# A change to a kernel

A Trainium2 kernel in Tile. Each change is traced through the code before it is run; then its result is given, and at the end why.

## The inputs

From the reference program:

~~~python
kernel_name = 'mk_gnn_resnorm_d2_gnn_r16_d9120f'
def setup_inputs(seed: int=0):
    np.random.seed(seed)
    _w = jnp.asarray
    def _rec_inputs():
        import jax
        import jax.numpy as jnp
        _gk = jax.random.key(seed)
        x = -0.0003713 + 1 * jax.random.normal(jax.random.fold_in(_gk, 1), (6250, 256), jnp.float32)
        src = jax.random.randint(jax.random.fold_in(_gk, 2), (100000,), 0, 6250, jnp.int32)
        dst = jnp.minimum((6250 * jax.random.uniform(jax.random.fold_in(_gk, 3), (100000,)) ** 2.0).astype(jnp.int32), 99999)
        _o = jnp.argsort(dst, stable=True)
        src = src[_o]
        dst = dst[_o]
        edge_type_8 = jax.random.randint(jax.random.fold_in(_gk, 12), (100000,), 0, 8, jnp.int32)
        return (x, src, dst, edge_type_8)
    x, src, dst, edge_type_8 = _rec_inputs()
    def _L0_gnn_setup():
        import jax, jax.numpy as jnp
        import numpy as np
        N, E, D, R, L = (3125, 15625, 256, 8, 3)
        key = jax.random.key(seed)
        k = jax.random.split(key, 7)
        scale = 1.0 / np.sqrt(D)
        x = jax.random.normal(k[0], (N, D), dtype=jnp.float32)
        edge_index = jax.random.randint(k[1], (2, E), 0, N, dtype=jnp.int64)
        edge_type = jax.random.randint(k[2], (E,), 0, R, dtype=jnp.int64)
        W_rel = jax.random.normal(k[3], (L, R, D, D), dtype=jnp.float32) * scale
        W_root = jax.random.normal(k[4], (L, D, D), dtype=jnp.float32) * scale
        bias = jax.random.normal(k[5], (L, D), dtype=jnp.float32) * 0.02
        return {'x': x, 'edge_index': edge_index, 'edge_type': edge_type, 'W_rel': W_rel, 'W_root': W_root, 'bias': bias}
    _L0_gnn_all = _L0_gnn_setup()
    _L0_gnn_in = {k: v for k, v in _L0_gnn_all.items() if k in ('W_rel', 'W_root', 'bias')}
    del _L0_gnn_all
    def _L1_gnn_setup():
        import jax, jax.numpy as jnp
        import numpy as np
        N, IN_CH, HEADS, OUT_CH, E = (3125, 256, 4, 64, 50000)
        key = jax.random.key(seed)
        k1, k2, k3, k4, k5 = jax.random.split(key, 5)
        x = jax.random.normal(k1, (N, IN_CH), dtype=jnp.float32)
        edge_index = jax.random.randint(k2, (2, E), 0, N, dtype=jnp.int64)
        bw = float(np.sqrt(6.0 / (IN_CH + HEADS * OUT_CH)))
        ba = float(np.sqrt(6.0 / (HEADS + OUT_CH)))
        weight = jax.random.uniform(k3, (IN_CH, HEADS * OUT_CH), jnp.float32, -bw, bw)
        attn_l = jax.random.uniform(k4, (HEADS, OUT_CH), jnp.float32, -ba, ba)
        attn_r = jax.random.uniform(k5, (HEADS, OUT_CH), jnp.float32, -ba, ba)
        return {'x': x, 'edge_index': edge_index, 'weight': weight, 'attn_l': attn_l, 'attn_r': attn_r}
    _L1_gnn_all = _L1_gnn_setup()
    _L1_gnn_in = {k: v for k, v in _L1_gnn_all.items() if k in ('weight', 'attn_l', 'attn_r')}
    del _L1_gnn_all
    return {'x': x, 'src': src, 'dst': dst, 'edge_type_8': edge_type_8, 'L0_gnn_W_rel': _L0_gnn_in['W_rel'], 'L0_gnn_W_root': _L0_gnn_in['W_root'], 'L0_gnn_bias': _L0_gnn_in['bias'], 'L1_gnn_weight': _L1_gnn_in['weight'], 'L1_gnn_attn_l': _L1_gnn_in['attn_l'], 'L1_gnn_attn_r': _L1_gnn_in['attn_r']}
~~~

## The kernel

This version passes the check below. Parts that the changes do not touch are left out, as marked.

~~~python
import math
from contextlib import ExitStack
from itertools import chain
import concourse.bass as bass
import concourse.tile as tile
from concourse import bass_isa, mybir
from concourse.bass import ds
from concourse.masks import make_identity
from concourse._compat import with_exitstack
F32 = mybir.dt.float32
I32 = mybir.dt.int32
BF16 = mybir.dt.bfloat16
# ... lines 13 to 18 left out
PSUM = bass.MemoryType.PSUM
# ... lines 20 to 24 left out
GT = 4
NS = (4, 3)
PAD = 32
MARGIN = 800
CHUNK = 64
HOTS = (128, 192, 192)
FIRST = 32
SELS = 6
LOWS = 3
NEAR = 450
DB = 32
PREP_AT = 151
PIECE = 6
WB = 32
# ... lines 39 to 45 stand in the diff
class Plan:
    def __init__(self, N, E, R):
        self.N, self.E = N, E
        self.NT = (N + P - 1) // P
        self.T = (E + P - 1) // P
        self.CH = (self.T + P - 1) // P
        self.W = []
        for c in range(self.CH * P // WB):
            f = min(1.0, (c + 1) * WB * P / E)
            step = 2.0 * N * f / E
            self.W.append(min(PAD, math.ceil(P * step + 5 * math.sqrt(P) * step + 2)))
        self.WMAX = max(self.W)
        self.THS = [self.skipped(h) for h in HOTS]
        self.TH = min(self.THS)
        self.bands = []
        for c in range(max(HOTS) // CHUNK):
            a, b = (E * math.sqrt(n * CHUNK / N) for n in (c, c + 1))
            self.bands.append((max(0, math.floor((a - NEAR - P) / P)),
                               math.ceil((b + NEAR + P) / P)))
        self.TC = self.bands[-1][1]
        self.K1 = self.TC + -self.TC % GT
        mid = (self.T + self.TH) // 2
        self.TM = min(range(mid - 16, mid + 16),
                      key=lambda t: (len(self.shared(t)), abs(t - mid)))
# ... lines 70 to 73 left out
    def skipped(self, hot):
        t = 0
        while self.hot_high(t) < hot - 0.01:
            t += 1
        return t - t % GT
    def order(self, th):
        g = [list(range(k, min(k + GT, self.T))) for k in range(th, self.T, GT)][::-1]
        a = [[t for t in k if t >= self.TM] for k in g if k[-1] >= self.TM]
        b = [[t for t in k if t < self.TM] for k in g if k[0] < self.TM]
        n = max(1, len(b) - LEAD)
        seq, k = [], 0
        for i, g in enumerate(b):
            while k < len(a) and k * n <= i * len(a):
                seq.append((0, a[k]))
                k += 1
            seq.append((1, g))
# ... lines 90 to 118 left out
):
    nc = tc.nc
    N, D = x.shape
    E = src.shape[0]
    L, R = w_rel.shape[0], w_rel.shape[1]
    H, DH = attn_l.shape
    KC = D // P
    pl = Plan(N, E, R)
    NT, T, CH, WMAX = pl.NT, pl.T, pl.CH, pl.WMAX
    LAST = N - (NT - 1) * P
    assert R * WMAX * KC <= 512 and E >= NT * P and NT <= P and NT % GT <= 1
    const = ctx.enter_context(tc.tile_pool(name="const", bufs=1))
    dram = ctx.enter_context(tc.tile_pool(name="dram", bufs=1, space=DRAM))
    xs = [x] + [dram.tile([N, D], F32, name=f"x{l}") for l in range(1, L)]
    xb = [dram.tile([N, 3 * D], BF16, name="xb0")] + [dram.tile([N, 3 * D], BF16, name=f"xb{l}") for l in range(1, L)]
    flag = const.tile([1, 1], I32, name="flag")
    fast(tc, const, pl, x, xs, xb, src, dst, edge_type, w_rel, w_root, bias, weight,
# ... lines 136 to 139 left out
def fast(tc, const, pl, x, xs, xb, src, dst, edge_type, w_rel, w_root, bias, weight,
         attn_l, attn_r, out, flag):
    nc = tc.nc
    N, D = x.shape
    E = src.shape[0]
    L, R = w_rel.shape[0], w_rel.shape[1]
    H, DH = attn_l.shape
    KC = D // P
    NT, T, CH, WMAX = pl.NT, pl.T, pl.CH, pl.WMAX
    KR = KC * R
    with ExitStack() as top:
        tab = top.enter_context(tc.tile_pool(name="tab", bufs=1))
        ident = tab.tile([P, P], F32, name="ident")
        idx = tab.tile([P, CH * P], I32, name="idx")
        key = tab.tile([P, CH * P], BF16, name="key")
        pos = tab.tile([1, CH * P], I32, name="pos")
        iota_p = tab.tile([P, 1], F32, name="iota_p")
        eps = tab.tile([P, 1], F32, name="eps")
        bias_b = tab.tile([P, L, D], F32, name="bias_b")
        w1x = tab.tile([P, KC, D + 2 * H], F32, name="w1x")
        altab = tab.tile([P, NT, H], F32, name="altab")
# ... lines 161 to 165 left out
        A = tab.tile([P, NT, CHUNK * R], U8, name="A")
        psi = top.enter_context(tc.tile_pool(name="psi", bufs=1, space=PSUM))
        iota = psi.tile([P, max(R * WMAX, NT * R)], F32, name="iota")
        hd = tab.tile([P, pl.TC], F32, name="hd")
        key1 = tab.tile([P, pl.K1 - pl.THS[-1]], BF16, name="key1")
        iota16 = tab.tile([P, NT * R], F16, name="iota16")
        dram = top.enter_context(tc.tile_pool(name="lanes", bufs=1, space=DRAM))
        lane = dram.tile([NT * P], I32, name="lane")
        edges = dram.tile([2 * P * P], I32, name="edges")
        cnts = [dram.tile([P, NT * CHUNK * R], U8, name=f"cnts{c}")
                for c in range(max(HOTS) // CHUNK)]
        with tc.tile_pool(name="ps_p", bufs=2, space=PSUM) as ps_p:
            tables(tc, pl, ps_p, src, dst, edge_type, ident, idx, key, pos, iota, iota_p,
                   lane, edges, hd, key1, iota16, hif, dt, flag, R, H)
        y = dram.tile([NT * P, D], F32, name="y")
        with ExitStack() as s:
            wp = s.enter_context(tc.tile_pool(name="wp", bufs=1))
            sp = s.enter_context(tc.tile_pool(name="sp", bufs=1))
            xp = s.enter_context(tc.tile_pool(name="xp", bufs=3))
            hp = s.enter_context(tc.tile_pool(name="hp", bufs=1))
            ps_w = s.enter_context(tc.tile_pool(name="ps_w", bufs=4, space=PSUM))
            ps_d = s.enter_context(tc.tile_pool(name="ps_d", bufs=1, space=PSUM))
            ps_h = s.enter_context(tc.tile_pool(name="ps_h", bufs=2, space=PSUM))
            mp = s.enter_context(tc.tile_pool(name="mp", bufs=7))
            op = s.enter_context(tc.tile_pool(name="op", bufs=AHEAD + 2))
            S = [sp.tile([P, KR, n * P + PAD], F32, name=f"S{f}") for f, n in enumerate(NS)]
            keep = {}
            hold = {j: sp.tile([P, D], F32, name=f"hold{j}") for j in sorted(pl.shared(pl.TM))}
            nc.vector.memset(eps, EPS)
            for t in S:
                nc.scalar.memzero(t)
            nc.sync.dma_start(bias_b, bias.rearrange("l d -> (l d)").partition_broadcast(P))
            fold_weights(tc, mp, w1x, weight, attn_l, attn_r)
            def load_w(l):
                q = nc.sync if l else nc.scalar
                wr = wp.tile([P, KC, R, D], F32, name="wr")
                wo = wp.tile([P, KC, D], F32, name="wo")
                for k in range(KC):
                    q.dma_start(
                        wr[:, k], w_rel[l, :, k * P:(k + 1) * P, :].rearrange("r p e -> p r e"))
# ... lines 206 to 213 stand in the diff
                        for j in pl.reach(g):
                            ready[f, j] = i
                    if (1, 0) not in ready:
# ... lines 217 to 223 stand in the diff
            attention(tc, pl, opn, A, al3, ga, hif, dt, yT0, iota, ident, eps, w1x, altab, y, out, H)
def tables(tc, pl, ps_t, src, dst, edge_type, ident, idx, key, pos, iota, iota_p, lane, edges, hd,
           key1, iota16, hif, dt, flag, R, H):
    nc = tc.nc
    E, NT, T, CH, WMAX = pl.E, pl.NT, pl.T, pl.CH, pl.WMAX
    TF = E // P
    with tc.tile_pool(name="prep", bufs=1) as prep:
        make_identity(nc, ident)
        row = prep.tile([P, iota.shape[1]], F32, name="row")
        nc.gpsimd.iota(row, pattern=[[1, iota.shape[1]]], base=0, channel_multiplier=0,
                       allow_small_or_imprecise_dtypes=True)
        nc.gpsimd.iota(iota_p, pattern=[[0, 1]], base=0, channel_multiplier=1,
                       allow_small_or_imprecise_dtypes=True)
        tn = prep.tile([P, CH], F32, name="tn")
        nc.gpsimd.iota(tn, pattern=[[P, CH]], base=0, channel_multiplier=1,
                       allow_small_or_imprecise_dtypes=True)
        nc.scalar.copy(iota, row)
        nc.scalar.copy(iota16, row[:, :NT * R])
        raw, flt = [], []
        for i, (a, eng) in enumerate(((src, nc.sync), (dst, nc.scalar), (edge_type, nc.sync))):
            r = prep.tile([P, CH, P], I32, name=f"raw{i}")
# ... lines 245 to 256 left out
            raw.append(r)
            flt.append(prep.tile([P, CH, P], F32, name=f"flt{i}"))
        sf, df, tf = flt
        parts = [(max(0, CH - 2), CH)]
        while parts[-1][0]:
            parts.append((max(0, parts[-1][0] - 4), parts[-1][0]))
        def turned(o, f, c0, c1):
            pt = ps_t.tile([P, 4 * P], F32, name="pt")
            for c in range(c0, c1):
                nc.tensor.transpose(pt[:, (c - c0) * P:(c - c0 + 1) * P], f[:, c], ident)
            nc.vector.tensor_copy(o[:, c0 * P:c1 * P], pt[:, :(c1 - c0) * P])
        for c0, c1 in parts:
            nc.vector.tensor_copy(sf[:, c0:c1], raw[0][:, c0:c1])
            turned(idx, sf, c0, c1)
        wm = prep.tile([P, CH], F32, name="wm")
# ... lines 272 to 274 left out
        wn = prep.tile([P, CH], F32, name="wn")
        nc.vector.tensor_scalar(wn, wm, 1.0, None, op0=ALU.add)
        lim = float(pl.N) / float(E) ** 2
        most = prep.tile([P, CH], F32, name="most")
# ... lines 279 to 282 left out
        least = prep.tile([P, CH], F32, name="least")
# ... lines 284 to 288 left out
        lo = prep.tile([P, CH], F32, name="lo")
        hi = prep.tile([P, CH], F32, name="hi")
        posf = prep.tile([P, CH], F32, name="posf")
        qt = prep.tile([P, CH], F32, name="qt")
        at = prep.tile([P, CH], F32, name="at")
# ... lines 294 to 299 left out
        def place(o, c0, c1):
# ... lines 301 to 305 left out
            if m0 < m1 and c0 <= m0 < c1:
                up = prep.tile([P, 1], F32, name="up")
# ... lines 308 to 349 left out
        hi_i = prep.tile([P, 2, P], I32, name="hi_i")
        pk = prep.tile([P, 2, P], F32, name="pk")
        pl_f = prep.tile([P, 2, P], F32, name="pl_f")
        tail = prep.tile([P, 2, P], F32, name="tail")
        lane_f = prep.tile([P, 2, P], F32, name="lane_f")
        s2 = raw[0][:, :2]
        nc.vector.tensor_scalar(tail, s2, float(NT // GT * GT * P) - 0.5, None, op0=ALU.is_gt)
# ... lines 357 to 366 left out
        nc.vector.scalar_tensor_tensor(pk, pl_f, float(R * GT), pk, op0=ALU.mult, op1=ALU.add)
        nc.vector.tensor_scalar(hi_i, s2, GT - 1, None, op0=ALU.bitwise_and)
# ... lines 369 to 371 left out
        nc.vector.scalar_tensor_tensor(pk, pl_f, float(R), pk, op0=ALU.mult, op1=ALU.add)
# ... lines 373 to 376 left out
        if TF < T:
            nc.vector.memset(key[:P - (E - TF * P), T - 1:T], -1.0)
        lane_i = prep.tile([P, P], I32, name="lane_i")
# ... lines 380 to 382 left out
        a = prep.tile([P, CH], F32, name="a")
        b = prep.tile([P, CH], F32, name="b")
        bad = prep.tile([P, CH], F32, name="bad")
# ... lines 386 to 395 left out
        for h in sorted(set(HOTS)):
# ... lines 397 to 400 left out
        for c, (t0, t1) in enumerate(pl.bands):
            if t0:
                nc.vector.tensor_scalar(a, hi, float(c * CHUNK) - 0.5, None, op0=ALU.is_gt)
# ... lines 404 to 406 left out
            nc.vector.tensor_scalar(a, lo, float((c + 1) * CHUNK) - 0.5, None, op0=ALU.is_lt)
# ... lines 408 to 412 left out
        tot = prep.tile([P, 1], F32, name="tot")
        one = prep.tile([P, P], F32, name="one")
# ... lines 415 to 419 left out
def fold_weights(tc, mp, w1x, weight, attn_l, attn_r):
    nc = tc.nc
    D = weight.shape[0]
    H, DH = attn_l.shape
    KC = D // P
    nc.sync.dma_start(w1x[:, :, :D], weight.rearrange("(k p) e -> p k e", p=P))
    for i, a in enumerate((attn_r, attn_l)):
        t = mp.tile([P, GT, 3 * D], BF16, name="msg").rearrange("p q d -> p (q d)").bitcast(
            F32)[:, :GT * D].rearrange("p (q d) -> p q d", d=D)
        ab, pr = t[:, 0], t[:, 1:1 + KC]
        nc.sync.dma_start(ab, a.rearrange("h d -> (h d)").partition_broadcast(P))
        nc.vector.tensor_tensor(pr, w1x[:, :, :D], ab.unsqueeze(1).to_broadcast([P, KC, D]),
                                ALU.mult)
        for k in range(KC):
# ... lines 434 to 445 stand in the diff
    table = xs[l]
    TH, HOT = pl.THS[l], HOTS[l]
    early_ones = A.rearrange("p j s -> p (j s)").bitcast(F32)
# ... lines 449 to 454 stand in the diff
    def onehot(i):
        g = groups[i][1]
        w = R * pl.W[g[0] // WB]
        if split(i):
            oh = op.tile([P, GT, R * pl.WMAX], BF16, name="oh")
        else:
            n = GT * R * pl.WMAX
            oh = early_ones[:, i % 6 * n:(i % 6 + 1) * n].rearrange("p (q w) -> p q w", q=GT)
        kk = key[:, g[0]:g[-1] + 1]
        if HOT == HOTS[-1] and g[-1] < pl.K1:
            kk = key1[:, g[0] - TH:g[-1] + 1 - TH]
        nc.vector.tensor_tensor(
            oh[:, :len(g), :w], iota[:, :w].unsqueeze(1).to_broadcast([P, len(g), w]),
            kk.unsqueeze(2).to_broadcast([P, len(g), w]), ALU.is_equal)
        return oh
    def places(i):
        f, g = groups[i]
        _, v = nc.values_load_multi_w_load_instructions(
            pos[0:1, g[0]:g[-1] + 1], engines=[DVE], min_val=0, max_val=NS[f] * P - 1,
            skip_runtime_bounds_check_because="a remainder of the ring's size")
        return v
    def gather(i):
        g = groups[i][1]
        msg = mp.tile([P, GT, 3 * D], BF16, name="msg")
        assert l or built or not split(i)
        if not split(i):
            msg = msg.rearrange("p q d -> p (q d)").bitcast(F32)[:, :GT * D].rearrange(
                "p (q d) -> p q d", d=D)
        for q, t in enumerate(g):
            nc.gpsimd.indirect_dma_start(
                out=msg[:, q, :], out_offset=None, in_=xb[l] if split(i) else table,
                in_offset=bass.IndirectOffsetOnAxis(ap=idx[:, t:t + 1], axis=0))
        return msg
    def windows(i, msg, oh):
# ... lines 489 to 493 left out
        for n, (q, t) in enumerate(reversed(list(enumerate(g)))):
            if n % nb == 0:
                pb = ps_w.tile([P, 512], F32, name="pw")
# ... lines 497 to 503 left out
            res.append((q, t, pw))
        return res
    def add(i, wins, vals):
        f, g = groups[i]
        n = NS[f]
        W = pl.W[g[0] // WB]
        for q, t, pw in wins:
            a, b = pl.touched(t)
            o = S[f][:, :, ds(vals[q], W)]
            ins = nc.vector.tensor_tensor(
                o, o, pw.rearrange("p (a b) -> p a b", b=W), ALU.add)
            for j in done[f][-n:] + going[f]:
                assert j > b or j == 0 < a
                if all((j - m) % n for m in range(a, b + 1)):
                    tc.declare_no_dep(ins.ins, group=f"used{l}_{f}_{j}",
                                      reason="the window lies in other node tiles of the ring")
            for h, j in ready:
                assert (h != f or j <= b or j in done[f]
                        or j % n not in [m % n for m in range(a, b + 1)])
    def load_rows(j):
        n = rows(j)
        t = xp.tile([P, D], F32, name="xin", bufs=3)
        if n < P:
            nc.vector.memset(t, 0.0)
        nc.sync.dma_start(t[:n], table[j * P:j * P + n, :])
        return t
    xres = {}
    def load_residual(j):
        n = rows(j)
        t = xres[j] = xp.tile([P, D], F32, name="xres", tag="xres", bufs=2)
        if n < P:
            nc.vector.memset(t, 0.0)
        nc.sync.dma_start(t[:n], x[j * P:j * P + n, :])
    def turn(t, xT=None):
        pt = ps_w.tile([P, 512], F32, name="pw")
        for k in range(KC):
            nc.tensor.transpose(pt[:, k * P:(k + 1) * P], t[:, k * P:(k + 1) * P], ident)
        if xT is None:
            xT = xp.tile([P, KC, P], F32, name="xT", bufs=4)
        nc.scalar.copy(xT.rearrange("p k n -> p (k n)"), pt[:, :D])
        return xT
    def fold(f, j):
        n = NS[f]
        if j % n == 0 and j:
            nc.vector.tensor_tensor(S[f][:, :, :PAD], S[f][:, :, :PAD], S[f][:, :, n * P:],
                                    ALU.add)
            nc.vector.memset(S[f][:, :, n * P:], 0.0)
    def cols(f, j):
        at = (j % NS[f]) * P
# ... lines 553 to 559 stand in the diff
            yield
        for k in range(KC):
            for r in range(R):
                i = nc.tensor.matmul(pd[:, :D], s[:, k * R + r], wr[:, k, r],
                                     start=(xT is None and k == r == 0), stop=(k == KC - 1 and r == R - 1))
                tc.add_to_no_dep_group(f"used{l}_{f}_{j}", i.ins)
                if k < KC - 1 or r < R - 1:
                    yield
# ... lines 568 to 574 stand in the diff
        i = nc.scalar.memzero(cols(f, j))
        tc.add_to_no_dep_group(f"used{l}_{f}_{j}", i.ins)
    def finish(f, j, pd):
        n = rows(j)
        if f == 1 and j in late:
            nc.vector.tensor_copy(hold[j], pd[:, :D])
# ... lines 581 to 583 left out
        if not final:
            hb = xp.tile([P, 3, D], BF16, name="hb", tag="yt", bufs=2)
            h = xp.tile([P, D], F32, name="h", bufs=2)
            rest = xp.tile([P, D], F32, name="hr", tag="xres", bufs=2)
            nc.vector.tensor_tensor(h, pd[:, :D], bias_b[:, l], ALU.add)
            nc.scalar.activation(hb[:, 0], h, AF.Relu)
            nc.scalar.activation(h, h, AF.Relu)
            yield
# ... lines 592 to 597 stand in the diff
            return
        nc.vector.tensor_tensor(pd[:, :D], pd[:, :D], bias_b[:, l], ALU.add)
        z = xp.tile([P, D], F32, name="h", bufs=2)
        nc.vector.scalar_tensor_tensor(z, pd[:, :D], 0.0, xres.pop(j), op0=ALU.max, op1=ALU.add)
        st = xp.tile([P, 6], F32, name="st")
        mv = xp.tile([P, 2], F32, name="mv")
        rs = xp.tile([P, 1], F32, name="rs")
        nc.vector.bn_stats(st, z)
        nc.vector.bn_aggr(mv, st)
        nc.scalar.activation(rs, mv[:, 1:2], AF.Sqrt, bias=eps)
        yield
        nc.vector.reciprocal(rs, rs)
        yt = xp.tile([P, D], F32, name="yt", tag="yt", bufs=2)
        nc.vector.tensor_scalar(yt, z, mv[:, 0:1], rs, op0=ALU.subtract, op1=ALU.mult)
        nc.sync.dma_start(y[j * P:(j + 1) * P, :], yt)
        log.append((step[0], (j, yt)))
    def logits(j, yt):
# ... lines 615 to 617 left out
        if prepared:
            opn.append(j)
        yT = turn(yt)
        yield
        yield
        pt = ps_w.tile([P, 512], F32, name="pw")
        for k in range(KC):
            nc.tensor.matmul(pt[:, :H], yT[:, k], w1x[:, k, D + H:D + 2 * H],
                             start=(k == 0), stop=(k == KC - 1))
        nc.vector.tensor_copy(altab[:, j], pt[:, :H])
    def buffer(k, dtype, cols):
        return hp.tile([P, cols], dtype, name=f"u{k}", tag=f"u{k}")
    def build():
        B = 2
        xr = buffer(0, F32, 1024)
        rest = buffer(1, F32, 1024)
        parts = buffer(2, BF16, 4096)
        blocks = [(j, min(B, NT - j)) for j in range(0, NT, B)]
        assert LAST == P or NT % B == 1
        def place(m):
            j, g = blocks[m]
            o = m % 2 * B * D
            n = min(N - j * P, g * P) // g
            return (slice(j * P, j * P + n * g), n, g,
                    xr[:n, o:o + g * D], rest[:n, o:o + g * D],
                    parts[:n, 3 * o:3 * (o + g * D)].rearrange("p (t c d) -> p t c d", c=3, d=D))
        def load(m):
            rs, n, g, v, _, _ = place(m)
            nc.sync.dma_start(v.rearrange("p (t d) -> p t d", d=D),
                              table[rs, :].rearrange("(p t) d -> p t d", t=g))
        load(0)
        yield 0, 1
        for m in range(len(blocks)):
            if m + 1 < len(blocks):
                load(m + 1)
            rs, n, g, v, w, z = place(m)
            v, w = (a.rearrange("p (t d) -> p t d", d=D) for a in (v, w))
            nc.scalar.copy(z[:, :, 0], v)
            nc.vector.tensor_tensor(w, v, z[:, :, 0], ALU.subtract)
            nc.scalar.copy(z[:, :, 1], w)
            yield 0, 1
            nc.vector.tensor_tensor(z[:, :, 2], w, z[:, :, 1], ALU.subtract)
            nc.sync.dma_start(xb[0][rs, :].rearrange("(p t) e -> p t e", t=g),
                              z.rearrange("p t c d -> p t (c d)"))
            yield 0, 1
    def starts(chunk, pace=ALL):
        LO, HI = pl.bands[chunk]
        M = CHUNK + 1
        CUT = 4096 // (2 * M)
        cmp_ = hp.tile([P, 4096], BF16, name="u2", tag="u2")
        if "one" not in keep:
            keep["one"] = hp.tile([P, 1], BF16, name="one")
            nc.vector.memset(keep["one"], 1.0)
            keep["hs"] = hp.tile([1, M], I32, name="hs")
            keep["wrong"] = hp.tile([1, 2], F32, name="wrong")
        one, hs, wrong = (keep[k] for k in ("one", "hs", "wrong"))
        pc = ps_h.tile([P, 512], F32, name="ph")
        for t0 in range(LO, HI, CUT):
            t1 = min(HI, t0 + CUT)
            o = (t0 - LO) // CUT % 2 * CUT * M
            c = cmp_[:, o:o + (t1 - t0) * M].rearrange("p (t n) -> p t n", n=M)
            nc.vector.tensor_tensor(
                c, iota[:, chunk * CHUNK:chunk * CHUNK + M].unsqueeze(1).to_broadcast([P, t1 - t0, M]),
                hd[:, t0:t1].unsqueeze(2).to_broadcast([P, t1 - t0, M]), ALU.is_gt)
            yield pace
            for t in range(t0, t1):
                nc.tensor.matmul(pc[0:1, :M], one, c[:, t - t0],
                                 start=(t == LO), stop=(t == HI - 1))
        work = buffer(0, F32, 1024)
        room, most, first = (work[0:1, i * CHUNK:(i + 1) * CHUNK] for i in range(3))
        rows_ = [pl.rows_of(n) for n in range(chunk * CHUNK, (chunk + 1) * CHUNK)]
        n0 = 0
        for n in range(1, CHUNK + 1):
            if n == CHUNK or rows_[n] != rows_[n0]:
                nc.vector.memset(most[:, n0:n], min(255.0, rows_[n0] * P) if rows_[n0] < 3
                                 else float(rows_[n0] * P))
                n0 = n
        nc.vector.tensor_copy(first, pc[0:1, :CHUNK])
        nc.vector.tensor_tensor(room, pc[0:1, 1:M], first, ALU.subtract)
        nc.vector.tensor_tensor(room, room, most, ALU.is_gt)
        nc.vector.tensor_scalar(hs, pc[0:1, :M], float(LO * P), None, op0=ALU.add)
        nc.vector.tensor_reduce(wrong[:, 0:1], room, AX.X, ALU.add)
# ... lines 700 to 707 stand in the diff
        nodes = range(chunk * CHUNK, (chunk + 1) * CHUNK)
        rows_ = {n: pl.rows_of(n) for n in nodes}
        many = [n for n in nodes if rows_[n] >= 3]
        G = 2
        place, at = {}, 0
        for n in nodes:
            if at < P < at + rows_[n]:
                at = P
            for i in range(rows_[n]):
                place[n, i] = at + i
            at += rows_[n]
        assert at <= G * P
        ei = buffer(0, I32, 4 * G * P)
        nc.vector.memset(ei[:, :G * P], 0)
        for a in range(nodes[0], nodes[-1], 4):
            _, v = nc.values_load_multi_w_load_instructions(
                hs[0:1, a - nodes[0]:a - nodes[0] + 4], engines=[SP], min_val=0, max_val=pl.bands[chunk][1] * P,
                skip_runtime_bounds_check_because="a number of edges of the first edge tiles")
            for n in range(a, a + 4):
                g, p = divmod(place[n, 0], P)
# ... lines 728 to 730 left out
            yield pace
        yield from pause(4)
        ef = ei[:, G * P:2 * G * P].bitcast(F32)
        nc.vector.tensor_copy(ef, ei[:, :G * P])
        yield from pause(1)
        pt = ps_w.tile([P, 512], F32, name="pw")
        for g in range(G):
            nc.tensor.transpose(pt[:, g * P:(g + 1) * P], ef[:, g * P:(g + 1) * P], ident)
        yield END
# ... lines 740 to 747 left out
        yield pace
# ... lines 749 to 751 left out
        work = hp.tile([P, 4096], BF16, name="u2", tag="u2")
        most = hp.tile([P, max(1, len(many))], F32, name="most")
        def low_of(k):
            return work[:, (k % LOWS) * LOW * P:(k % LOWS + 1) * LOW * P].rearrange(
                "p (a b) -> p a b", b=P)
        def sel_of(m):
            o = LOWS * LOW * P + (m % SELS) * NT * R
            return work[:, o:o + NT * R]
        for m in range(len(pairs) + SELS - 2):
            if m < len(pairs):
                n, i = pairs[m]
                q = place[n, i]
                if (q // LOW) not in lows:
                    lows[q // LOW] = low_of(len(lows))
                    b = q // LOW * LOW
                    nc.vector.tensor_tensor(
                        lows[q // LOW], iota[:, :P].unsqueeze(1).to_broadcast([P, LOW, P]),
                        lanes[:, b:b + LOW].unsqueeze(2).to_broadcast([P, LOW, P]), ALU.is_equal)
                oh = sel_of(m)
                nc.vector.tensor_scalar(oh, iota16, float(512 * n), keys[:, q:q + 1],
                                        op0=ALU.add, op1=ALU.is_equal)
                made.append((n, i, lows[q // LOW][:, q % LOW], oh))
# ... lines 774 to 785 left out
            if m % 2:
                yield pace
# ... lines 788 to 790 left out
        over = hp.tile([P, 2], F32, name="over")
        nc.vector.tensor_reduce(over[:, 0:1], most, AX.X, ALU.max)
        nc.vector.tensor_scalar(over[:, 1:2], over[:, 0:1], 255.5, None, op0=ALU.is_gt)
        ones = hp.tile([P, 1], F32, name="ones")
        nc.vector.memset(ones, 1.0)
        pc = ps_h.tile([P, 512], F32, name="ph")
# ... lines 797 to 808 stand in the diff
            "p (k c) -> p k c", k=KC) for c in cs]
        at = len(cs) * 4 * KC * C
        kept = [room[:, at + i * len(cs) * B * C:at + (i + 1) * len(cs) * B * C] for i in range(2)]
        ts, cns, tops = {}, {}, {}
        def load_counts(m):
            js = loads[m]
# ... lines 815 to 822 stand in the diff
            if full < len(js):
                nc.vector.memset(t[:, full], 0.0)
                nc.sync.dma_start(t[:LAST, full], table[(js[0] + full) * P:N, :])
            if full:
                assert full in (1, GT)
                nc.sync.dma_start(t[:, :full], table[js[0] * P:(js[0] + full) * P, :].rearrange(
                    "(p t) d -> p t d", p=P))
# ... lines 830 to 835 stand in the diff
                                    top[:, :g * D], ALU.subtract)
        def cast(n):
            m, c = units[n]
            g = len(loads[m])
            cn = cns[n] = buffer(2 + n % 2, F32R, B * C)
            nc.scalar.copy(cn[:, :g * C], kept[m % 2][:, c * B * C:c * B * C + g * C])
        def multiply(n, k):
            m, c = units[n]
            ph = ps_h.tile([P, 512], F32, name="ph")
            g = len(loads[m])
            for i in range(g):
                for part in tops[m]:
                    nc.tensor.matmul(
# ... lines 849 to 855 stand in the diff
            o = sums[c][:, k]
            if m == 0:
                nc.vector.tensor_copy(o, ph[:, :C])
# ... lines 859 to 864 stand in the diff
        split_rows(0)
        cast(0)
        for n, (m, c) in enumerate(units):
            more = m + 1 < len(loads)
            yield HEAVY
            ph = multiply(n, 0)
            yield MID
            if c == 0 and more:
                load_counts(m + 1)
            if n + 1 < len(units):
                cast(n + 1)
            yield END
            add_up(n, 0, ph)
            yield HEAVY
# ... lines 879 to 892 stand in the diff
            for k in range(KC):
# ... lines 894 to 902 stand in the diff
        low, high = halves(A)
        prepared.append(True)
        split3(nc, xp, al3.rearrange("p c j h -> p c (j h)"), altab.rearrange("p j h -> p (j h)"))
        B = 4
        parts = [range(a, min(a + B, NT)) for a in range(0, NT, B)]
        ints = {}
        for m in range(len(parts) + 2):
            todo = []
            if 0 <= m - 1 < len(parts):
# ... lines 912 to 914 left out
                for k, o in enumerate((low, high)):
                    nc.vector.tensor_scalar(o[:, e], t[:, k * B * P:k * B * P + len(js) * P],
                                            iota_p, None, op0=ALU.is_equal)
            if m < len(parts):
                js = parts[m]
                ints[m] = buffer(0, I32, GT * D)
                e = slice(js[0] * P, (js[-1] + 1) * P)
                for k, a in enumerate((lane, dst)):
                    nc.sync.dma_start(ints[m][:, k * B * P:k * B * P + len(js) * P],
                                      a[e].partition_broadcast(P))
            if m >= 2:
                js = parts[m - 2]
                t = buffer(1, F32, GT * D)
                mask = t[:, :len(js) * NT].rearrange("p (a b) -> p a b", b=NT)
                nc.vector.tensor_tensor(
                    mask, iota[:, :NT].unsqueeze(1).to_broadcast([P, len(js), NT]),
                    hif[:, js[0]:js[-1] + 1].unsqueeze(2).to_broadcast([P, len(js), NT]),
                    ALU.is_equal)
                for j0 in range(js[0], js[-1] + 1, 2):
                    n = min(2, js[-1] + 1 - j0)
                    pb = ps_w.tile([P, 512], F32, name="pw")
# ... lines 936 to 942 left out
                    todo.append((j0, n, pb))
            yield
            for j0, n, pb in todo:
                sel = t[:, B * NT:B * NT + n * NT * H].rearrange("p (a j h) -> p a j h", a=n, h=H)
# ... lines 947 to 952 left out
            yield
    last = {}
    for (f, j), i in ready.items():
        if f == 0 or j not in late:
            last[j] = (i, f)
    fetch = {}
    for j, (i, f) in last.items():
        fetch.setdefault(max(0, i - 5), []).append(j)
    early = {}
    for j, (i, f) in last.items():
        early.setdefault(max(0, i - 2), []).append(j)
    held, turned, xTs = {}, [], {}
# ... lines 965 to 1000 stand in the diff
    closing = []
    def close():
        for c in closing[:]:
            if next(c, True):
                closing.remove(c)
    for i in range(NG + 5):
        ahead = i >= PREP_AT
        assert not final or not ahead or summed
# ... lines 1009 to 1014 stand in the diff
            held[j] = load_rows(j)
        if i < NG:
            msg = gather(i)
            vals = places(i)
        if i + AHEAD < NG:
            ohs.append(onehot(i + AHEAD))
        for f, j, pd in fin:
            closing.append(finish(f, j, pd))
        close()
        for j, yt in [t for k, t in log if k <= i - 2]:
            closing.append(logits(j, yt))
            next(closing[-1], None)
        log = [(k, t) for k, t in log if k > i - 2]
# ... lines 1028 to 1034 stand in the diff
        n = PIECE * max(1, len(turned)) if i < NG else KC * (R + 1)
        while turned and n > 0:
            spent[0] += DENSE_US
            if next(turned[0], False) is False:
                turned.pop(0)
                break
# ... lines 1041 to 1045 left out
        work(2)
        if ahead:
            next(prep, None)
        for j in sorted(early.get(i, []), reverse=True):
            xTs[j] = turn(held.pop(j))
            spent[0] += TURN_US
        for f, j in sorted((k for k, r in ready.items() if r == i), key=lambda k: -k[1]):
# ... lines 1053 to 1063 stand in the diff
    mv = pool.tile([P, n, 2], F32, name=f"mv_{tag}")
    rs = pool.tile([P, n], F32, name=f"rs_{tag}")
    for t in range(n):
        nc.vector.bn_stats(st[:, t], z[:, t])
        nc.vector.bn_aggr(mv[:, t], st[:, t])
    nc.scalar.activation(rs, mv[:, :, 1], AF.Sqrt, bias=eps)
# ... lines 1070 to 1073 left out
def store(nc, out, o, j0, g):
    N = out.shape[0]
    NT = (N + P - 1) // P
# ... lines 1077 to 1091 left out
def halves(A):
    v = A.rearrange("p j s -> p (j s)").bitcast(BF16)
    n = v.shape[1] // 2
    return v[:, :n], v[:, n:]
def split3(nc, pool, o, v):
    r = pool.tile(list(v.shape), F32, name="rest", bufs=1)
# ... lines 1098 to 1102 left out
def attention(tc, pl, opn, A, al3, ga, hif, dt, yT0, iota, ident, eps, w1x, altab, y, out, H):
    nc = tc.nc
    NT = pl.NT
    D = y.shape[1]
    KC = D // P
# ... lines 1108 to 1110 left out
    assert HD == P
    G = min(7, 512 // ((NL + 1) * 3 * H))
    with ExitStack() as s:
# ... lines 1114 to 1129 left out
        nc.vector.tensor_tensor(ohd, iota[:, :DB].unsqueeze(1).to_broadcast([P, NT, DB]),
# ... lines 1131 to 1142 left out
        for k in range(KC):
            nc.tensor.matmul(px[:, :2 * H], yT0[:, k], w1x[:, k, D:D + 2 * H],
                             start=(k == 0), stop=(k == KC - 1))
        v = q1.tile([P, NL + 1, H], F32, name="v")
        assert opn[0] == 0
# ... lines 1148 to 1164 left out
        C = NL * 3 * H
# ... lines 1166 to 1209 left out
        def summed(js, po, yg):
# ... lines 1211 to 1246 left out
        pos = {0: weighted(parts[0])}
# ... lines 1248 to 1263 left out
def general(tc, x, src, dst, edge_type, w_rel, w_root, bias, weight, attn_l, attn_r, out):
    nc = tc.nc
    N, D = x.shape
    E = src.shape[0]
    L, R = w_rel.shape[0], w_rel.shape[1]
    H, DH = attn_l.shape
    KC = D // P
    NT = (N + P - 1) // P
    NP = NT * P
    EB = P * GK
    NB = (E + EB - 1) // EB
# ... lines 1275 to 1280 left out
    CW = GCW
    with ExitStack() as ctx:
        const = ctx.enter_context(tc.tile_pool(name="gconst", bufs=1))
        dram = ctx.enter_context(tc.tile_pool(name="gdram", bufs=1, space=DRAM))
        ident = const.tile([P, P], F32, name="gident")
        make_identity(nc, ident)
        iota = const.tile([P, GWIN], F32, name="giota")
        nc.gpsimd.iota(iota, pattern=[[1, GWIN]], base=0, channel_multiplier=0,
                       allow_small_or_imprecise_dtypes=True)
        eps = const.tile([P, 1], F32, name="geps")
# ... lines 1291 to 1309 left out
        with ExitStack() as s:
            idxp = s.enter_context(tc.tile_pool(name="gidxp", bufs=1))
            wp = s.enter_context(tc.tile_pool(name="gw", bufs=1))
            p2 = s.enter_context(tc.tile_pool(name="gp2", bufs=2))
            ps_t = s.enter_context(tc.tile_pool(name="gps_t", bufs=2, space=PSUM))
            ps_m = s.enter_context(tc.tile_pool(name="gps_m", bufs=3, space=PSUM))
            ps_w = s.enter_context(tc.tile_pool(name="gps_w", bufs=2, space=PSUM))
            idx = idxp.tile([P, NB, GK], I32, name="gidx_t")
# ... lines 1318 to 1327 left out
            with tc.tile_pool(name="gprep", bufs=1) as prep:
# ... lines 1329 to 1357 left out
            def dense(l, wr, wo):
                for c in range((NP + CW - 1) // CW):
# ... lines 1360 to 1362 left out
                    xT = p2.tile([P, KC, CW], F32, name="gxT")
# ... lines 1364 to 1424 left out
            for l in range(L):
                wr = wp.tile([P, KC, R, D], F32, name="gwr")
                wo = wp.tile([P, KC, D], F32, name="gwo")
# ... lines 1428 to 1516 left out
def kernel(**inputs):
# ... lines 1518 to 1523 left out
    for name in _INS:
        a = _np.ascontiguousarray(inputs[name])
        arrays[f"in_{name}_dram"] = a
        args.append(nc.dram_tensor(f"in_{name}_dram", a.shape, mybir.dt.from_np(a.dtype),
                                   kind="ExternalInput").ap())
    shape = inputs["x"].shape
    args.append(nc.dram_tensor("out_0_dram", shape, F32, kind="ExternalOutput").ap())
# ... lines 1531 to 1534 left out
~~~

## The check

Each version is built for the chip and then run in the instruction-level simulator with its race detector on. The run must end, and the outputs must be finite and agree with the reference within bounds. A version can fail by a data race, a semaphore race, a deadlock, NaN or inf, wrong values, a read of memory that it has not written, or a refusal by the build. The simulator fills memory that was never written with NaN and refuses most reads of bytes that still belong to an earlier tile. Tile gives a tile its slot at its first write; tiles of one tag take their slots in the order in which the code first writes them, while other ready work may be reordered; a deadlock over slots is found when the kernel is built. The race detector takes semaphore waits and drains, with what follows from them, as order. Queue order serves between TensorE's matmuls and transposes, except in the row-tile case below; on another engine it does not order a compute instruction's write after an earlier compute instruction's read, whatever the distance. It also counts as data races, when nothing orders them, two engines on one PSUM bank and 32-partition quadrant, reads included; two matmuls from different row tiles of one tiling mode into one bank and quadrant; and two Pool instructions in which different Q7 cores both read or both write the same 16 partitions, the cores being counted from each operand's start partition. A wait on an engine's compute instruction covers its earlier compute instructions. Most reads of SBUF or PSUM bytes last written under another tensor's name are refused, padding included.

## Change 1, to the kernel above

~~~diff
--- before.py
+++ after.py
@@ -39,7 +39,8 @@
 STEP, SLACK, HOT_US, DENSE_US, TURN_US = 5.0, 3.0, 1.9, 0.432, 0.45
 AHEAD = 4
 ALL, HEAD, HEAVY, MID, END = (0, 1, 2), (0,), (0, 3), (1,), (2,)
-LEAD = 6
+LEAD = 10
+FILL = 5
 GWIN = 256
 GK = 8
 GCW = 512
@@ -206,8 +207,11 @@
                     q.dma_start(wo[:, k], w_root[l, k * P:(k + 1) * P, :])
                 return wr, wo
             with tc.manual_schedule():
+                keep.update(
+                    tick=[0], want=[HEAD], job=[], stored=[set() for _ in range(L)],
+                    left=[h // CHUNK * KC * ((NT + GT - 1) // GT) for h in HOTS],
+                    cleared=[[] for _ in range(L)], summed=[[] for _ in range(L)])
                 for l in range(L):
-                    wr, wo = load_w(l)
                     groups = pl.order(pl.THS[l])
                     ready = {}
                     for i, (f, g) in enumerate(groups):
@@ -217,7 +221,7 @@
                         ready[1, 0] = ready[1, 3] + 6
                     opn = layer(
                         tc, pl, l, l == L - 1, groups, ready, S, hold, A, hd, key1, edges, cnts, flag,
-                        idx, key, pos, iota, iota16, ident, wr, wo, bias_b, x, xs, xb, eps, w1x, altab, y,
+                        idx, key, pos, iota, iota16, ident, load_w, bias_b, x, xs, xb, eps, w1x, altab, y,
                         (al3, ga, hif, yT0, lane, dst, iota_p), keep,
                         mp, op, xp, hp, ps_w, ps_d, ps_h, H)
         with tc.manual_schedule():
@@ -434,12 +438,12 @@
             nc.vector.tensor_reduce(w1x[:, k, D + i * H:D + (i + 1) * H],
                                     pr[:, k].rearrange("p (h d) -> p h d", h=H), AX.X, ALU.add)
 def layer(tc, pl, l, final, groups, ready, S, hold, A, hd, key1, edges, cnts, flag, idx, key, pos, iota,
-          iota16, ident, wr, wo, bias_b, x, xs, xb, eps, w1x, altab, y, att, keep, mp, op, xp, hp, ps_w, ps_d,
+          iota16, ident, load_w, bias_b, x, xs, xb, eps, w1x, altab, y, att, keep, mp, op, xp, hp, ps_w, ps_d,
           ps_h, H):
     nc = tc.nc
     N, D = x.shape
     KC = D // P
-    R = wr.shape[2]
+    R = S[0].shape[1] // KC
     NT = pl.NT
     LAST = N - (NT - 1) * P
     NG = len(groups)
@@ -449,6 +453,8 @@
     def split(i):
         return l > 0 or i >= FIRST
     done, going = ([], []), ([], [])
+    tick, left = keep["tick"], keep["left"]
+    weights = [load_w(0)] if l == 0 else []
     late = {j for f, j in ready if f == 0}
     def rows(j):
         return P if j < NT - 1 else LAST
@@ -553,7 +559,10 @@
         return S[f][:, :, at:at + P]
     def dense(f, j, xT):
         pd = ps_d.tile([P, 512], F32, name="pd")
+        wr, wo = weights[0]
         s = cols(f, j)
+        if final and xT is not None:
+            load_residual(j)
         going[f].append(j)
         for k in range(KC if xT is not None else 0):
             nc.tensor.matmul(pd[:, :D], xT[:, k], wo[:, k], start=(k == 0), stop=False)
@@ -568,7 +577,7 @@
         going[f].remove(j)
         done[f].append(j)
         fin.append((f, j, pd))
-    cleared = []
+    cleared, summed = keep["cleared"][l], keep["summed"][l]
     def clear(f, j):
         if f == 1:
             cleared.append(j)
@@ -592,6 +601,7 @@
             nc.vector.tensor_tensor(rest, h, hb[:, 0], ALU.subtract)
             nc.scalar.copy(hb[:, 1], rest)
             nc.sync.dma_start(xs[l + 1][j * P:j * P + n, :], h[:n])
+            keep["stored"][l].add(j)
             yield
             nc.vector.tensor_tensor(hb[:, 2], rest, hb[:, 1], ALU.subtract)
             nc.sync.dma_start(xb[l + 1][j * P:j * P + n, :], hb[:n].rearrange("p c d -> p (c d)"))
@@ -700,8 +710,8 @@
         nc.vector.tensor_tensor(flag, flag, wrong[:, 0:1], ALU.add)
         yield pace
     def pause(k):
-        until = step[0] + k
-        while step[0] < until:
+        until = tick[0] + k
+        while tick[0] < until:
             yield HEAD
     def count(chunk, pace=ALL):
         hs = keep["hs"]
@@ -797,12 +807,13 @@
         nc.tensor.matmul(pc[0:1, 0:1], ones, over[:, 1:2], start=True, stop=True)
         nc.vector.tensor_tensor(flag, flag, pc[0:1, 0:1], ALU.add)
         yield pace
-    def products():
+    def products(l):
         B = GT
         C = CHUNK * R
         assert C == 512
-        cs = range(HOT // CHUNK)
-        loads = [range(a, min(a + B, NT)) for a in range(0, NT, B)]
+        cs = range(HOTS[l] // CHUNK)
+        table = xs[l]
+        loads = [range(a, min(a + B, NT)) for a in range(0, NT, B)][::-1]
         units = [(m, c) for m in range(len(loads)) for c in cs]
         room = A.rearrange("p j s -> p (j s)")
         sums = [room[:, c * 4 * KC * C:(c + 1) * 4 * KC * C].bitcast(F32).rearrange(
@@ -815,8 +826,12 @@
             for c in cs:
                 nc.sync.dma_start(kept[m % 2][:, c * B * C:c * B * C + len(js) * C],
                                   cnts[c][:, js[0] * C:(js[-1] + 1) * C])
+        def stored(m):
+            return keep["layer"] == l or keep["stored"][l - 1].issuperset(loads[m])
         def load(m):
             js = loads[m]
+            assert stored(m)
+            keep["loaded"] = tick[0]
             t = ts[m] = mp.tile([P, GT, 3 * D], BF16, name="msg").rearrange(
                 "p q d -> p (q d)").bitcast(F32)[:, :B * D].rearrange("p (q d) -> p q d", d=D)
             full = len(js) if js[-1] < NT - 1 or LAST == P else len(js) - 1
@@ -830,6 +845,7 @@
         def split_rows(m):
             g = len(loads[m])
             t = ts.pop(m)
+            keep["loaded"] = None
             top, rest = tops[m] = buffer(0, F32R, B * D), buffer(1, F32R, B * D)
             nc.scalar.copy(top[:, :g * D], t[:, :g].rearrange("p t d -> p (t d)"))
             nc.vector.tensor_tensor(rest[:, :g * D], t[:, :g].rearrange("p t d -> p (t d)"),
@@ -849,7 +865,7 @@
                         ph[:, :C], part[:, i * D + k * P:i * D + (k + 1) * P],
                         cns[n][:, i * C:(i + 1) * C], start=(i == 0 and part is tops[m][0]),
                         stop=(i == g - 1 and part is tops[m][1]))
-            left[0] -= 1
+            left[l] -= 1
             return ph
         def add_up(n, k, ph):
             m, c = units[n]
@@ -859,6 +875,8 @@
             else:
                 nc.vector.tensor_tensor(o, o, ph[:, :C], ALU.add)
         load_counts(0)
+        while not stored(0):
+            yield HEAD
         load(0)
         yield from pause(3)
         yield MID
@@ -879,14 +897,16 @@
             ph = multiply(n, 1)
             yield MID
             if c == len(cs) - 2 and more:
+                while not stored(m + 1):
+                    yield HEAD
                 load(m + 1)
             if c == len(cs) - 1 and more:
                 split_rows(m + 1)
             yield END
             add_up(n, 1, ph)
-            if c == len(cs) - 1 and not late_hot(step[0]):
+            if c == len(cs) - 1 and keep["layer"] == l and not keep["late"]():
                 yield HEAD
-        while not {3, 4} <= set(cleared):
+        while not {3, 4} <= set(keep["cleared"][l]):
             yield HEAD
         for c in cs:
             j, at = divmod(c * CHUNK, P)
@@ -894,9 +914,8 @@
                 o = cols(1, j)[:, k * R:(k + 1) * R, at:at + CHUNK]
                 nc.vector.tensor_tensor(
                     o, o, sums[c][:, k].rearrange("p (n r) -> p r n", r=R), ALU.add)
-        summed.append(True)
+        keep["summed"][l].append(True)
         yield HEAD
-    summed = []
     al3, ga, hif, yT0, lane, dst, iota_p = att
     prepared, opn = [], [0]
     def prepare():
@@ -965,36 +984,40 @@
     ohs = [onehot(i) for i in range(min(AHEAD, NG))]
     fin, log = [], []
     def jobs():
-        if l == 0:
-            yield from build()
-            built.append(True)
-            while step[0] < FIRST:
-                yield HEAD
-        for c in range(HOTS[l - 1] // CHUNK if l else 0, HOT // CHUNK):
-            yield from starts(c)
-            yield from count(c)
-        yield from products()
+        yield from build()
+        built.append(True)
+        while tick[0] < FIRST:
+            yield HEAD
+        for m in range(len(xs)):
+            for c in range(HOTS[m - 1] // CHUNK if m else 0, HOTS[m] // CHUNK):
+                yield from starts(c)
+                yield from count(c)
+            yield from products(m)
         while True:
             yield ()
-    def light(i):
-        return spent[0] < STEP * i + SLACK or late_hot(i)
-    def late_hot(i):
-        return left[0] * 1.2 > last_step - i
-    def work(place):
-        if place in want[0] and (want[0] != HEAVY or light(step[0])):
-            n = left[0]
+    def light():
+        waits = keep.get("loaded")
+        return (spent[0] < STEP * step[0] + SLACK or late_hot()
+                or waits is not None and tick[0] - waits >= 3)
+    def late_hot():
+        return left[l] * 1.2 > last_step - step[0]
+    def work(place, free=False):
+        if place in want[0] and (want[0] != HEAVY or free or light()):
+            n = sum(left)
             want[0] = next(job)
-            if left[0] < n:
+            if sum(left) < n:
                 spent[0] += HOT_US
     def length(i):
         g = groups[i][1]
         w = R * pl.W[g[0] // WB] / 2400
         return len(g) * KC * (3 * max(0.026, w) if split(i) else 4 * w)
-    want, step, spent = [HEAD], [0], [0.0]
-    left = [HOT // CHUNK * KC * ((NT + GT - 1) // GT)]
+    want, step, spent = keep["want"], [0], [0.0]
+    keep["layer"], keep["late"] = l, late_hot
     last_step = ready[1, 1] if ready[1, 1] < ready[1, 0] else ready[1, 3]
     built = []
-    job = jobs()
+    if l == 0:
+        keep["job"].append(jobs())
+    job = keep["job"][0]
     prep = prepare() if final else iter(())
     if final:
         nc.vector.memset(altab, 0.0)
@@ -1009,6 +1032,7 @@
         if ahead:
             next(prep, None)
         step[0] = i
+        tick[0] += 1
         spent[0] = max(spent[0], STEP * i)
         work(0)
         for j in sorted(fetch.get(i, []), reverse=True):
@@ -1028,7 +1052,12 @@
         for f, j, pd in fin:
             clear(f, j)
         fin.clear()
+        if i == 1 and l:
+            weights.append(load_w(l))
         if i < NG:
+            if i == 0 and l:
+                for p in FILL * (0, 1, 2):
+                    work(p, True)
             wins = windows(i, msg, ohs.pop(0))
             spent[0] += length(i)
         work(1)
@@ -1053,11 +1082,9 @@
             fold(f, j)
             kept = f == 1 and j in late
             assert summed or f == 0 or j > 1
-            if final and not kept:
-                load_residual(j)
             turned.append(dense(f, j, None if kept else xTs.pop(j)))
     assert not (turned or fin or log or held or xTs or closing)
-    assert next(job) == () and next(prep, 0) == 0
+    assert summed and (not final or next(job) == ()) and next(prep, 0) == 0
     return sorted(opn)
 def layernorm(nc, pool, o, z, n, eps, tag):
     st = pool.tile([P, n, 6], F32, name=f"st_{tag}")
~~~

### Trace

1. The diff, hunk by hunk.
- `LEAD` 6 to 10; new `FILL = 5`.
- `keep` gains `tick`, `want`, `job`, `stored`, `left`, `cleared`, `summed`; `load_w(l)` leaves the layer loop and is passed to `layer`.
- `R` comes from `S[0].shape[1] // KC`.
- `weights` is filled at once for layer 0 only.
- `dense` takes `wr, wo = weights[0]` and, in the final layer, calls `load_residual(j)` (tag `xres`, 2 slots).
- `cleared`, `summed` become per-layer lists in `keep`.
- `finish` records `keep["stored"][l].add(j)` after the store to `xs[l + 1]`.
- `pause` counts `tick`.
- `products(l)`: `loads` reversed, `stored(m)` gate, `keep["loaded"]`; touches `A`, `cnts`, `xs[l]`, tags `msg`, `u0` to `u3`, `ph`, `S[1]`.
- `jobs` is one generator for all layers; `light`, `late_hot`, `work` adapted.
- Main loop: `load_w(l)` at `i == 1`, fill work at `i == 0`, the old `load_residual` removed, final assertion changed.

2. Numbers. N = 6250, NT = 49, LAST = 106, T = 782, KC = 2, KR = 16, so R = 16 // 2 = 8, equal to the old `wr.shape[2]`. `left` = [2·2·13, 3·2·13, 3·2·13] = [52, 78, 78]. `loads` has 13 entries, now [48], [44..47], ..., [0..3]. Units are 26, 39, 39 with two `multiply` calls each, which gives 52, 78, 78 decrements and matches `left`.

3. Does the single generator use stale layer-0 names? `jobs` is created under `if l == 0`, so `starts`, `count`, `products`, `buffer` and `cols` are layer 0's closures. `products(l)` rebinds `l`, `cs` and `table = xs[l]`, and reaches layer state through `keep`. `pause` reads the shared `tick`. `cols` needs only `S`. The printed lines of `starts` and `count` take `chunk`, not `l`. Chunks run 0, 1 for m = 0, chunk 2 for m = 1, none for m = 2. `built` is layer 0's list, and `assert l or built or not split(i)` needs it only there.

4. Reversed loads. First trip, m = 0: js = [48], `js[-1] < NT - 1` is false, so `full` = 0. The branch `full < len(js)` runs `memset(t[:, 0], 0.0)` and loads 106 rows from `table[6144:N]`; `if full:` is skipped. `split_rows` reads `t[:, :1]`, all 128 partitions written. `load_counts(0)` writes 512 bytes per chunk at `c * B * C`, and `cast` reads `g * C` = 512 of them. `add_up` with `m == 0` still copies a full `ph[:, :C]` into `sums`. Middle trip m = 1: [44..47], `full` = 4 = GT. Last trip m = 12: [0..3], `full` = 4. `start` and `stop` follow `i == 0` and `i == g - 1` for g = 1 and 4 alike. Only the order of the fp32 sums changes.

5. Can `products(l)` read `xs[l]` before layer l−1 wrote it? `load(0)` and `load(m + 1)` stand behind `while not stored(...)`, and `stored` needs all of `loads[m]` in `keep["stored"][l - 1]`, which is filled on the line after the `dma_start` into `xs[l + 1]`. The read is therefore traced after the write on a DRAM tile, and Tile places the wait. When `keep["layer"] == l`, the earlier layer has passed `assert not (... closing)`, so every store is traced. For l = 0 the first clause is true and index −1 is never evaluated. The new gate sits at `c == len(cs) - 2`: c = 0 in layer 0, c = 1 later, ahead of `split_rows(m + 1)` at the last c.

6. Does early work on the next layer clobber `A` or `S[1]`? `sums` for layer m+1 is rewritten only after `products(m)` has traced its final adds into `cols(1, j)`, the last readers of `sums`. Those adds for layer m wait on `{3, 4} <= keep["cleared"][m]`, a list that only layer m's `clear` fills, so they cannot land in the previous layer's ring. `early_ones` aliases `A` only where `split(i)` is false, that is layer 0 with i < 32, all written by step 27. `tick` is i + 1, so `while tick[0] < FIRST` releases one step sooner, at i = 31; `starts(0)` and the edge loads of `count(0)`, with `pause(4)` and `pause(1)`, lie before the next write to `A`, which `count(0)` makes ahead of `products`. `windows(31)` is traced by then.

7. Does the `msg` slot held across steps deadlock? The pool has 7 slots. `t` is written in `load(m)` and last read in `split_rows(m)`; each step's `gather` takes one more slot. After `load(m + 1)` come `yield END`, then the last unit's `yield HEAVY`, `MID`, `END`, `HEAVY`, `MID`, then `split_rows`. The HEAVY gates open once `tick[0] - waits >= 3`, and HEAVY = (0, 3) includes place 0, which runs every step. Load at step s, place 1: END at s, first HEAVY at latest s+3, second at s+4, `split_rows` at s+4, place 1. That is `t` plus gathers s+1 to s+4, with gather s already read by `windows(s)`: at most 6 of 7. For `load(0)`: `pause(3)`, then `yield MID`, then `split_rows(0)`, about 3 steps. Across a layer boundary the 5 tail steps gather nothing. No cycle forms on these counts.

8. Weights, pool `wp` with one slot per tag. `load_w(l)` at `i == 1` follows every dense matmul of layer l−1, since `turned` is asserted empty, so the slot is released. Is `weights[0]` read too soon? `dense` is a generator, appended at the end of step i and first advanced in step i + 1, after the `i == 1` line. Even a tile ready at step 0 finds the list filled. The `left`, `work(p, True)` fill at `i == 0` uses no weights.

9. The moved residual load. `xT is not None` equals the old `not kept`. It now runs when `dense` starts, one dense at a time because `ps_d` has one slot and the loop advances `turned[0]` only. `finish` pops `xres` in the step after that dense ends, ahead of the next dense start, so at most 2 tiles are live against `bufs=2`. The kept case returns through `hold[j]` in lines 581 to 583, which are left out. In the final layer `rest` under the same tag is not made.

10. Build assertions. `LEAD` changes `n = max(1, len(b) - LEAD)`, so front 0's groups are issued earlier relative to front 1. The assertions in `add` and `assert not final or not ahead or summed` at `PREP_AT` = 151 depend on `reach`, `touched`, `shared` and lines 90 onward, which are left out. Starting the products earlier moves `summed` earlier, which eases the second assertion; `prepare` shares `A`, `u0` and `u1` only after it. At the end of the final layer `next(job) == ()` holds once `products(2)` has yielded its last HEAD. `late_hot` reads `left[l]` of the running layer, 0 once its products are done, and only paces work. No tile is added, so space is unchanged.

11. Weighing. No printed line gives a certain fault. The possible ones, in order met: a pacing assertion upset by `LEAD = 10`, then a slot cycle on `msg`, which step 7 bounds. The riskiest new access is the read of `xs[l]` during layer l−1, closed by `while not stored(m + 1): yield HEAD` with the record made after the store. The version is expected to pass.

Verdict before the run: it passes the check (chance of passing: 77 in 100).

### Result

The version passed the check.

## Why change 1 passed

A near version deadlocked:

~~~text
DeadlockException: Deadlock detected!
Tile xres_37388 (needed by I-37389, InstDMACopy from kernel.py::542) is waiting for a slot of tag 'xres' (without tag= or offset=, a tile's tag is its name) of pool 'xp' (bufs=2); all of that tag's slots are held by xres_37234, xres_37386.
Tile pd_37565 (needed by I-37566, InstMatmult from kernel.py::566) is waiting for a slot of tag 'pd' (without tag= or offset=, a tile's tag is its name) of pool 'ps_d' (bufs=1); all of that tag's slots are held by pd_37304.
[cut]
~~~

From that version to this one:

~~~diff
--- before.py
+++ after.py
@@ -562,4 +562,6 @@
         wr, wo = weights[0]
         s = cols(f, j)
+        if final and xT is not None:
+            load_residual(j)
         going[f].append(j)
         for k in range(KC if xT is not None else 0):
@@ -1081,6 +1083,4 @@
             kept = f == 1 and j in late
             assert summed or f == 0 or j > 1
-            if final and not kept:
-                load_residual(j)
             turned.append(dense(f, j, None if kept else xTs.pop(j)))
     assert not (turned or fin or log or held or xTs or closing)
~~~

The place most open to a break is tag `xres`, `bufs=2`. A slot is taken at the write in `load_residual` and given back only after `finish` reads `xres.pop(j)`, which follows that tile's `dense`. This version loads inside `dense`, under `if final and xT is not None:`. The loop advances `turned[0]` alone and does `break` after `turned.pop(0)`. On the printed lines the next `dense` starts a step later, after `close()` has run `finish` past its read. Live residual tiles stay within two, however many tiles queue in `turned`. The rule comes from the code.

The near version loads under `if final and not kept:`, once per tile that becomes ready. Its message shows three tiles for two slots: xres_37388 waits on xres_37234 and xres_37386. The ids 37386 and 37388 suggest two loads in one step. pd_37565 waits on pd_37304, so no later `dense` starts, and the residual of a queued tile is not read. The message is cut. Likely the stalled I-37389 holds later `nc.sync` loads, under `manual_schedule`, that work ahead of the freeing `finish` needs.

The original kernel has the same early load and passes. Its pacing with `LEAD = 6` likely never queued a third tile in this way; that cause alone is not run.

On a chip. No chip run of this version is shown, and a pass in the simulator leaves that open.

The trace in hindsight. The forecast was right. Step 9 decided it: it tied the residual load to the start of `dense` and bounded live `xres` tiles at 2. Step 11 left `xres` out of its ranking and named the read of `xs[l]` as riskiest, while the near run deadlocked on `xres`. Step 9 rested partly on left-out lines, in `finish` and after the `turned` loop. Step 10 rested on the unprinted `reach`, `touched` and `shared`. The pass settles that the build assertions hold with `LEAD = 10` and that `msg` forms no slot cycle.

To carry over. When a change alters the pacing of a hand-ordered loop, count the live tiles of each small-`bufs` tag that is written when work is queued and read when it finishes. A write placed at the start of the serialized consumer keeps that count independent of the queue's length.
